# Expert MLP stage: token-major gate and up projections, fp16 hidden split with tensor-engine transposes, typed fp16 weight store, and a new PSUM and semaphore layout

A Trainium2 kernel in raw Bass, reviewed for correctness before it was run.

## The reference

~~~python
import numpy as np
import jax
import jax.numpy as jnp
def _softmax(x, axis=-1):
    return jax.nn.softmax(x, axis=axis)
def _gelu(x):
    return jax.nn.gelu(x, approximate=True)
def _silu(x):
    return jax.nn.silu(x)
def _sigmoid(x):
    return jax.nn.sigmoid(x)
def _layernorm(x, axis=-1, eps=1e-05):
    m = jnp.mean(x, axis=axis, keepdims=True)
    v = jnp.var(x, axis=axis, keepdims=True)
    return (x - m) / jnp.sqrt(v + eps)
def _scatter_add(tgt, idx, src, axis=0):
    return tgt.at[idx].add(src)
def _segment_sum(src, seg, n):
    return jax.ops.segment_sum(src, seg, n)
kernel_name = 'mk_sandwich_d1_jaxref_r4_ddfb4d'
def setup_inputs(seed: int=0):
    np.random.seed(seed)
    _w = jnp.asarray
    def _L0_attn_setup():
        import jax, jax.numpy as jnp
        import numpy as np
        H = 256
        NH = 16
        HD = H // NH
        EPS = 1e-05
        def _attn_block(x, ln_gamma, ln_beta, W_qkv, b_qkv, W_out, b_out):
            B, S, _ = x.shape
            mu = jnp.mean(x, axis=-1, keepdims=True)
            var = jnp.mean(jnp.square(x - mu), axis=-1, keepdims=True)
            xn = (x - mu) / jnp.sqrt(var + EPS) * ln_gamma + ln_beta
            qkv = jnp.einsum('bsh,oh->bso', xn, W_qkv) + b_qkv
            qkv = qkv.reshape(B, S, 3, NH, HD).transpose(2, 0, 3, 1, 4)
            q, k, v = (qkv[0], qkv[1], qkv[2])
            scores = jnp.einsum('bhqd,bhkd->bhqk', q, k) / jnp.sqrt(jnp.asarray(HD, x.dtype))
            probs = jax.nn.softmax(scores, axis=-1)
            ctx = jnp.einsum('bhqk,bhkd->bhqd', probs, v)
            ctx = ctx.transpose(0, 2, 1, 3).reshape(B, S, H)
            out = jnp.einsum('bsh,oh->bso', ctx, W_out) + b_out
            return x + out
        key = jax.random.key(seed)
        ks = jax.random.split(key, 5)
        b_qkv = float(np.sqrt(6.0 / (H + 3 * H)))
        b_out = float(np.sqrt(6.0 / (H + H)))
        return {'hidden_states': jax.random.normal(ks[0], (2, 512, H), dtype=jnp.float32), 'ln_gamma': jnp.ones((H,), jnp.float32), 'ln_beta': jnp.zeros((H,), jnp.float32), 'W_qkv': jax.random.uniform(ks[1], (3 * H, H), jnp.float32, -b_qkv, b_qkv), 'b_qkv': jnp.zeros((3 * H,), jnp.float32), 'W_out': jax.random.uniform(ks[2], (H, H), jnp.float32, -b_out, b_out), 'b_out': jnp.zeros((H,), jnp.float32)}
    _L0_attn_in = _L0_attn_setup()
    def _L0_ffn_setup():
        import jax, jax.numpy as jnp
        import numpy as np
        TOP_K = 2
        key = jax.random.key(seed)
        k1, k2, k3, k4, k5 = jax.random.split(key, 5)
        B, S, D, F, E = (2, 256, 256, 512, 8)
        return {'x': jax.random.normal(k1, (B, S, D), dtype=jnp.float32), 'router_kernel_DE': jax.random.normal(k2, (D, E), dtype=jnp.float32) * 0.02, 'kernel_gating_EDF': jax.random.normal(k3, (E, D, F), dtype=jnp.float32) * 0.02, 'kernel_up_EDF': jax.random.normal(k4, (E, D, F), dtype=jnp.float32) * 0.02, 'kernel_down_EFD': jax.random.normal(k5, (E, F, D), dtype=jnp.float32) * 0.02}
    _L0_ffn_in = _L0_ffn_setup()
    _d = {'L0_attn_hidden_states': _L0_attn_in['hidden_states'], 'L0_attn_ln_gamma': _L0_attn_in['ln_gamma'], 'L0_attn_ln_beta': _L0_attn_in['ln_beta'], 'L0_attn_W_qkv': _L0_attn_in['W_qkv'], 'L0_attn_b_qkv': _L0_attn_in['b_qkv'], 'L0_attn_W_out': _L0_attn_in['W_out'], 'L0_attn_b_out': _L0_attn_in['b_out'], 'L0_ffn_router_kernel_DE': _L0_ffn_in['router_kernel_DE'], 'L0_ffn_kernel_gating_EDF': _L0_ffn_in['kernel_gating_EDF'], 'L0_ffn_kernel_up_EDF': _L0_ffn_in['kernel_up_EDF'], 'L0_ffn_kernel_down_EFD': _L0_ffn_in['kernel_down_EFD']}
    _x0 = _d['L0_attn_hidden_states']
    _d['L0_attn_hidden_states'] = jax.random.normal(jax.random.fold_in(jax.random.key(seed), 1), (16, 512, 256), dtype=_x0.dtype)
    del _x0
    return _d
def reference(L0_attn_hidden_states, L0_attn_ln_gamma, L0_attn_ln_beta, L0_attn_W_qkv, L0_attn_b_qkv, L0_attn_W_out, L0_attn_b_out, L0_ffn_router_kernel_DE, L0_ffn_kernel_gating_EDF, L0_ffn_kernel_up_EDF, L0_ffn_kernel_down_EFD):
    def _L0_attn_ref(hidden_states, ln_gamma, ln_beta, W_qkv, b_qkv, W_out, b_out):
        import jax, jax.numpy as jnp
        import numpy as np
        H = 256
        NH = 16
        HD = H // NH
        EPS = 1e-05
        def _attn_block(x, ln_gamma, ln_beta, W_qkv, b_qkv, W_out, b_out):
            B, S, _ = x.shape
            mu = jnp.mean(x, axis=-1, keepdims=True)
            var = jnp.mean(jnp.square(x - mu), axis=-1, keepdims=True)
            xn = (x - mu) / jnp.sqrt(var + EPS) * ln_gamma + ln_beta
            qkv = jnp.einsum('bsh,oh->bso', xn, W_qkv) + b_qkv
            qkv = qkv.reshape(B, S, 3, NH, HD).transpose(2, 0, 3, 1, 4)
            q, k, v = (qkv[0], qkv[1], qkv[2])
            scores = jnp.einsum('bhqd,bhkd->bhqk', q, k) / jnp.sqrt(jnp.asarray(HD, x.dtype))
            probs = jax.nn.softmax(scores, axis=-1)
            ctx = jnp.einsum('bhqk,bhkd->bhqd', probs, v)
            ctx = ctx.transpose(0, 2, 1, 3).reshape(B, S, H)
            out = jnp.einsum('bsh,oh->bso', ctx, W_out) + b_out
            return x + out
        return _attn_block(hidden_states, ln_gamma, ln_beta, W_qkv, b_qkv, W_out, b_out)
    def _L0_ffn_ref(x, router_kernel_DE, kernel_gating_EDF, kernel_up_EDF, kernel_down_EFD):
        import jax, jax.numpy as jnp
        import numpy as np
        TOP_K = 2
        E = router_kernel_DE.shape[-1]
        x = x.astype(jnp.float32)
        logits_BSE = jnp.einsum('BSD,DE->BSE', x, router_kernel_DE)
        probs_BSE = jax.nn.softmax(logits_BSE.astype(jnp.float32), axis=-1)
        weights_BSK, indices_BSK = jax.lax.top_k(probs_BSE, TOP_K)
        norm_weights_BSK = jax.nn.softmax(weights_BSK, axis=-1)
        one_hot_BSKE = jax.nn.one_hot(indices_BSK, num_classes=E, dtype=x.dtype)
        full_weights_BSE = jnp.sum(one_hot_BSKE * norm_weights_BSK[..., None], axis=2)
        gating_BSEF = jnp.einsum('BSD,EDF->BSEF', x, kernel_gating_EDF)
        act_BSEF = jax.nn.silu(gating_BSEF)
        up_BSEF = jnp.einsum('BSD,EDF->BSEF', x, kernel_up_EDF)
        fuse_BSEF = act_BSEF * up_BSEF
        down_BSED = jnp.einsum('BSEF,EFD->BSED', fuse_BSEF, kernel_down_EFD)
        out_BSD = jnp.einsum('BSED,BSE->BSD', down_BSED, full_weights_BSE)
        return out_BSD.astype(jnp.float32)
    x = L0_attn_hidden_states
    x = x + _layernorm(_L0_attn_ref(_layernorm(x, axis=-1), L0_attn_ln_gamma, L0_attn_ln_beta, L0_attn_W_qkv, L0_attn_b_qkv, L0_attn_W_out, L0_attn_b_out), axis=-1)
    x = x + _layernorm(_L0_ffn_ref(_layernorm(x, axis=-1), L0_ffn_router_kernel_DE, L0_ffn_kernel_gating_EDF, L0_ffn_kernel_up_EDF, L0_ffn_kernel_down_EFD), axis=-1)
    return x
_drawn_inputs = setup_inputs
def setup_inputs(seed=0):
    import zlib
    import numpy as np
    out = dict(_drawn_inputs(seed))
    spreads = {'L0_attn_ln_gamma': (1.0, 0.2),
     'L0_attn_ln_beta': (0.0, 0.1),
     'L0_attn_b_qkv': (0.0, 0.1),
     'L0_attn_b_out': (0.0, 0.1)}
    factors = {}
    for name, (base, spread) in spreads.items():
        noise = np.random.default_rng([zlib.crc32(name.encode()), seed]).standard_normal(out[name].shape)
        drawn = base * np.exp(spread * noise) if base else spread * noise
        out[name] = jnp.asarray(drawn.astype(out[name].dtype))
    for name, factor in factors.items():
        out[name] = (out[name] * factor).astype(out[name].dtype)
    return out
~~~

## The kernel before

This version passed the check below.

Parts that the change does not touch are left out, as marked.

~~~python
from contextlib import ExitStack
import concourse.bass as bass
from concourse import mybir
F32 = mybir.dt.float32
F32R = mybir.dt.float32r
F16 = mybir.dt.float16
I32 = mybir.dt.int32
U8 = mybir.dt.uint8
ALU = mybir.AluOpType
ACT = mybir.ActivationFunctionType
AX_X = mybir.AxisListType.X
P = 128
NH = 16
HD = 16
EPS = 1e-5
G = 4
HG = NH // G
VW = 32
KR = 96
KM = KR + 2
def split3(pe, out, stat_hi, stat_lo, mov_hi, mov_lo):
    n = len(stat_hi)
    for c in range(n):
# ... lines 24 to 31 left out
def prepare_weights(nc, W, w_qkv, b_qkv, w_out, b_out, gamma, beta, xn2_d, table_d, cleared):
    with ExitStack() as ctx:
        def sb(name, shape, dt=F32):
            return ctx.enter_context(nc.sbuf_tensor(name, shape, dt))
        def sem(name):
            return ctx.enter_context(nc.semaphore(name))
# ... lines 38 to 47 left out
        bank = [ctx.enter_context(nc.psum_tensor(f"prep_bank{i}", [P, 512], F32)) for i in range(2)]
# ... lines 49 to 59 left out
        T = xn2_d.shape[0] - P
# ... lines 61 to 66 left out
        with nc.Block() as block:
# ... lines 68 to 109 left out
            def _(pe):
# ... lines 111 to 120 left out
                for c in range(2):
                    last = nc.tensor.matmul(bank[0][:, 0:256], bv_wide[:, c, :], wo_t[:, c, :], start=(c == 0), stop=(c == 1))
                last.then_inc(bo_ready, 1)
            @block.scalar
            def _(act):
                act.wait_ge(loaded, 96)
                for n, (kind, o, c) in enumerate(jobs):
# ... lines 128 to 132 left out
                    else:
                        nc.scalar.activation(wo_t[:, c, cols], bank[n % 2][:, 0:P], ACT.Copy).then_inc(raw_done, 1)
                        nc.scalar.activation(W["wo_hi"][:, c, cols], bank[n % 2][:, 0:P], ACT.Copy).then_inc(hi_done, 1)
            @block.vector
            def _(dve):
                nc.vector.memset(zeros[:], 0.0).then_inc(zeros_ready, 1)
                dve.wait_ge(filler_step, 8)
                nc.vector.tensor_scalar(filler[:, :, :, 2], filler[:, :, :, 2], 511, None, ALU.bitwise_and).then_inc(filler_step, 1)
                nc.vector.tensor_scalar(dest_base[:], dest_base[:], 4, None, ALU.arith_shift_right).then_inc(filler_step, 1)
                dve.wait_ge(filler_step, 10)
                nc.vector.tensor_copy(dest_first[:], dest_base[:]).then_inc(filler_step, 1)
                dve.wait_ge(filler_step, 11)
                nc.vector.tensor_scalar(dest_first[:], dest_first[:], 512.0, float(KE * T), ALU.mult, ALU.add).then_inc(filler_step, 1)
                dve.wait_ge(filler_step, 12)
                nc.vector.tensor_scalar(filler[:, :, :, 2], filler[:, :, :, 2], dest_first[:], None, ALU.add).then_inc(filler_step, 1)
                dve.wait_ge(loaded, 96)
                nc.vector.tensor_tensor(wbeta[:], wq_in[:], beta_rows[:].unsqueeze(1).to_broadcast([P, 6, 256]), ALU.mult).then_inc(bias_step, 1)
# ... lines 150 to 155 left out
                for n, (kind, o, c) in enumerate(jobs):
                    dve.wait_ge(hi_done, n + 1)
                    cols = slice(o * P, (o + 1) * P)
                    if kind == "q":
                        nc.vector.scalar_tensor_tensor(out=W["wq_lo"][:, c, cols], in0=bank[n % 2][:, 0:P],
                                                       scalar=gamma_col[:, c:c + 1], in1=W["wq_hi"][:, c, cols].bitcast(F32),
                                                       op0=ALU.mult, op1=ALU.subtract).then_inc(lo_done, 1)
                    else:
                        nc.vector.tensor_tensor(W["wo_lo"][:, c, cols], bank[n % 2][:, 0:P],
                                                W["wo_hi"][:, c, cols].bitcast(F32), ALU.subtract).then_inc(lo_done, 1)
                dve.wait_ge(bo_ready, 1)
                nc.vector.tensor_tensor(W["bo"][:], bank[0][:, 0:256], bo_rows[:], ALU.add).then_inc(bo_done, 1)
                dve.wait_ge(bo_done, 1)
USES = [
# ... lines 170 to 184 left out
PER = {"mt": 4, "v": 2, "cx": 4, "zt": 2, "cn": 2, "qk": 4, "xt": 2, "out": 2, "lg": 1}
NB = 3
BANK = {(kind, i): n % NB for n, (_, kind, i, _) in enumerate(USES)}
def attention(nc, W, x, y_d, x2_d, xn2_d, lg_d, qk_d, mt_d, router, w_src, w_max):
    B = x.shape[0]
    with ExitStack() as ctx:
        def sb(name, shape, dt=F32):
            return ctx.enter_context(nc.sbuf_tensor("a_" + name, shape, dt))
        def sem(name):
            return ctx.enter_context(nc.semaphore("a_" + name))
# ... lines 195 to 225 left out
        misc = [ctx.enter_context(nc.psum_tensor(f"misc{i}", [P, 512], F32)) for i in range(NB)]
        sm = [ctx.enter_context(nc.psum_tensor(f"sm{i}", [P, 512], F32)) for i in range(2)]
        stp = [ctx.enter_context(nc.psum_tensor(f"stp{i}", [P, 512], F32)) for i in range(2)]
        cacc = ctx.enter_context(nc.psum_tensor("cacc", [P, 512], F32))
# ... lines 230 to 274 left out
        with nc.Block() as block:
# ... lines 276 to 480 left out
            def _(act):
                sc = nc.scalar
                def extra(b, kind, i, lag):
# ... lines 484 to 500 left out
                    elif kind == "ctx":
                        n = 4 * d + i
                        wait(act, pv_done, 4 * (n + 1))
                        wait(act, full["cx"], n - 1)
                        sc.activation(ctx_t[:, i % 2, :], cacc[:], ACT.Copy).then_inc(ctx_evac, 1)
                    elif kind == "cn":
                        wait(act, full["out"], 2 * d)
                        sc.activation(c_hi[:, i, :], bank[:], ACT.Copy).then_inc(cnh, 1)
                    elif kind == "xt":
                        wait(act, full["lg"], d)
                        sc.activation(x_t[:, i, :], bank[:], ACT.Copy).then_inc(free["xt"], 1)
                    elif kind == "lg":
                        wait(act, lg_out, 16 * d)
                        sc.activation(lgt[:], bank[0:8, :], ACT.Copy).then_inc(free["lg"], 1)
                    elif kind == "xn_hi":
                        wait(act, xn2_done, 4 * (d + 1))
                        wait(act, xn2_out, 16 * d)
                        sc.activation(xn_s[:, :, 0, :], xn2[:], ACT.Copy, scale=XS).then_inc(xn_hi, 1)
                    elif kind == "w_load":
                        load_w(i)
                    elif kind == "z":
                        wait(act, y_done, 4 * (d + 1))
                        wait(act, rstd[1], 6 * (d + 1))
                        wait(act, full["zt"], 2 * d)
                        for t in range(4):
                            sc.activation(z[:, t, :], y[:, t, :], ACT.Copy, scale=r2[:, t:t + 1]).then_inc(z_done, 1)
                def load_w(n):
                    if n < 12:
# ... lines 529 to 539 left out
                def body(b):
                    for s in range(16):
# ... lines 542 to 544 left out
                        for r in range(4):
                            if there(b, 0):
# ... lines 547 to 549 left out
                                wait(act, st_full, 4 * q + r + 1)
                                sc.activation(probs[:, j % 2, r, :], stp[r % 2][:], ACT.Exp, scale=HD ** -0.5).then_inc(exp_done, 1)
                            if r == 0:
                                for kind, i, lag in extras.get(s, []):
# ... lines 554 to 556 left out
            def _(dve):
# ... lines 558 to 565 left out
                def normal(k, dst, src, done):
                    for t in range(4):
                        ve.tensor_scalar(dst[:, t, :], src[:, t, :], st[k][:, t, 0:1], rs[k][:, t:t + 1],
                                         ALU.subtract, ALU.mult).then_inc(done, 1)
                def extra(b, kind, i, lag):
                    if not there(b, lag):
# ... lines 572 to 575 left out
                    if kind == "mt":
                        wait(dve, full["mt"], n + 1)
                        wait(dve, mt_w, 16 * (n - 1))
                        ve.tensor_scalar(mt[:, i % 2, 0, :], bank[0:16, 0:P], -1.0, None, ALU.mult).then_inc(mth, 1)
                        wait(dve, mth, n + 1)
                        ve.scalar_tensor_tensor(out=mt[:, i % 2, 1, :], in0=bank[0:16, 0:P], scalar=-1.0,
                                                in1=mt[:, i % 2, 0, :].bitcast(F32), op0=ALU.mult,
                                                op1=ALU.subtract).then_inc(free["mt"], 1)
                    elif kind == "cx":
                        wait(dve, full["cx"], n + 1)
                        wait(dve, full["cn"], 2 * d)
                        v = bank[:].rearrange("p (t h d) -> p t h d", t=4, h=HG)
                        ve.reciprocal(rsum[:].rearrange("p (t h) -> p t h", t=4), v[:, :, :, HD]).then_inc(recip, 1)
# ... lines 589 to 593 left out
                    elif kind == "zt":
                        wait(dve, zt_hi, 2 * d + i + 1)
                        ve.tensor_tensor(z_lo[:, i, :], bank[:], z_hi[:, i, :].bitcast(F32), ALU.subtract).then_inc(free["zt"], 1)
                    elif kind == "cn":
                        wait(dve, cnh, 2 * d + i + 1)
                        ve.tensor_tensor(c_lo[:, i, :], bank[:], c_hi[:, i, :].bitcast(F32), ALU.subtract).then_inc(free["cn"], 1)
                    elif kind == "qk":
                        wait(dve, qkh, n + 1)
                        col = (i % 2) * 2 + i // 2
                        ve.scalar_tensor_tensor(out=qk_lo[:, i, :], in0=bank[:], scalar=W["b_col"][:, col:col + 1],
                                                in1=qk_hi[:, i, :].bitcast(F32), op0=ALU.add,
                                                op1=ALU.subtract).then_inc(free["qk"], 1)
                    elif kind == "out":
                        wait(dve, full["out"], 2 * d + i + 1)
                        wait(dve, yp_done, d + 1)
                        wait(dve, x2_done, d)
# ... lines 610 to 620 left out
                    elif kind == "xn2":
                        wait(dve, rstd[4], 2 * (d + 1))
                        wait(dve, full["xt"], 2 * d)
                        wait(dve, xn_lo, d)
                        normal(4, xn2, x2, xn2_done)
                    elif kind == "xn_lo":
                        wait(dve, xn_hi, d + 1)
                        ve.scalar_tensor_tensor(out=xn_s[:, :, 1, :], in0=xn2[:], scalar=XS, in1=xn_s[:, :, 0, :],
                                                op0=ALU.mult, op1=ALU.subtract).then_inc(xn_lo, 1)
                    elif kind == "stats1":
                        wait(dve, x_in, 16 * (d + 1))
# ... lines 632 to 646 left out
                def body(b):
                    for s in range(16):
# ... lines 649 to 653 left out
                        for r in range(4):
                            if there(b, int(g >= 2)):
                                if j == 0 and r == 0:
                                    wait(dve, full["mt"], 4 * da + ga - 1)
                                wait(dve, sm_full, 64 * da + 16 * ga + 4 * j + r + 1)
                                ve.reduce_max(mx[:, ga % 2, 4 * j + r:4 * j + r + 1], sm[r % 2][:], AX_X).then_inc(max_done[r % 2], 1)
                            if r == 1:
                                for kind, i, lag in extras.get(s, []):
                                    extra(b, kind, i, lag)
                iterations(dve, body)
def shared(nc, ctx):
    def sb(name, shape, dt=F32):
        return ctx.enter_context(nc.sbuf_tensor(name, shape, dt))
    return {
        "wq_hi": sb("wq_hi", [P, 2, 768], F32R), "wq_lo": sb("wq_lo", [P, 2, 768], F32R),
        "wo_hi": sb("wo_hi", [P, 2, 256], F32R), "wo_lo": sb("wo_lo", [P, 2, 256], F32R),
        "b_col": sb("b_col", [P, 6]), "bo": sb("bo", [P, 256]),
        "v_aug": sb("v_aug", [P, 4, NH, VW]),
        "q_st": sb("q_st", [KM, G, HG, 512], F32R), "k_st": sb("k_st", [KM, G, HG, 512], F32R),
    }
E = 8
F = 512
KE = 2
WB = 3 * 1024 * 2
XS = 1024.0
U = 8
UP = 4
def tiles_of(T):
    n = KE * T // P + E - 1
    return -(-n // U) * U
def region(T):
    return -(-(T // P + E) // 16) * 16 * P
def route(nc, R, lg_d, table_d, T, w_loader, cleared):
    NT = T // P
    RT = region(T)
    with ExitStack() as ctx:
        def sb(name, shape, dt=F32):
            return ctx.enter_context(nc.sbuf_tensor("r_" + name, shape, dt))
        def sem(name):
            return ctx.enter_context(nc.semaphore("r_" + name))
# ... lines 694 to 714 left out
        bank = [ctx.enter_context(nc.psum_tensor(f"r_bank{i}", [P, 512], F32)) for i in range(3)]
        lg_in, const, turned = sem("lg_in"), sem("const"), sem("turned")
        step = sem("step")
        exp_in, exp_out = sem("exp_in"), sem("exp_out")
        hot_ready, counted = sem("hot_ready"), sem("counted")
        slots_ready, scattered = sem("slots_ready"), sem("scattered")
        w_in, w_hi, w_lo = sem("w_in"), sem("w_hi"), sem("w_lo")
        pay_clear, wm_turned, wm_diag, wm_wide, scaled = sem("pay_clear"), sem("wm_turned"), sem("wm_diag"), sem("wm_wide"), sem("scaled")
        wm = sb("wm", [P, 3])
        wm_col = sb("wm_col", [3, 1])
        diag = sb("diag", [3, 3])
        sbank = ctx.enter_context(nc.psum_tensor("r_sbank", [P, 512], F32))
        w_src, raw = w_loader
        parts = [(e, k) for e in range(E) for k in range(3)]
        def part_of(which, e, k):
            return R[which][:, e * WB + k * 2048:e * WB + (k + 1) * 2048].bitcast(F16)
        with nc.Block() as block:
            @block.sync
            def _(sp):
                sp.dma_start(lgs[:], lg_d).then_inc(lg_in, 16)
                for n, (e, k) in enumerate(parts):
                    if n >= 3:
                        sp.wait_ge(w_lo, n - 2)
                    if n:
                        sp.wait_ge(w_in, 16 * n)
                    sp.dma_start(raw[:, n % 3, :].rearrange("p (c f) -> p c f", c=2 if k < 2 else 4), w_src[k][e]).then_inc(w_in, 16)
            @block.gpsimd
            def _(pool):
                nc.gpsimd.memset(pay[:], 0).then_inc(pay_clear, 1)
                pool.wait_ge(pay_clear, 1)
                nc.gpsimd.memset(before[:], 1.0).then_inc(const, 1)
# ... lines 746 to 764 left out
                for t in range(NT):
                    for k in range(KE):
                        pool.indirect_dma_start(table_d, bass.IndirectOffsetOnAxis(ap=slot_i[:, t, k:k + 1], axis=0),
                                                pay[:, t, k, :], None).then_inc(scattered, 16)
                pool.wait_ge(scattered, 16 * NT * KE)
            @block.tensor
            def _(pe):
# ... lines 772 to 777 left out
                for t in range(NT):
                    last = nc.tensor.transpose(bank[0][:, t * E:(t + 1) * E], lgs[:, t * P:(t + 1) * P], R["ident"][0:E, 0:E])
                last.then_inc(turned, 1)
                pe.wait_ge(hot_ready, 1)
                pe.wait_ge(const, 3)
# ... lines 783 to 786 left out
            def _(act):
                def split_hi(n):
                    e, k = parts[n]
                    act.wait_ge(w_in, 16 * (n + 1))
                    nc.scalar.activation(part_of("hi", e, k), raw[:, n % 3, :], ACT.Copy, scale=R["w_scale"][:, k:k + 1]).then_inc(w_hi, 1)
                act.wait_ge(scaled, 1)
                act.wait_ge(exp_in, 1)
# ... lines 794 to 801 left out
            def _(dve):
# ... lines 803 to 812 left out
                def split_lo(n):
                    e, k = parts[n]
                    dve.wait_ge(w_hi, n + 1)
                    ve.scalar_tensor_tensor(out=part_of("lo", e, k), in0=raw[:, n % 3, :], scalar=R["w_scale"][:, k:k + 1],
                                            in1=part_of("hi", e, k), op0=ALU.mult, op1=ALU.subtract).then_inc(w_lo, 1)
                chain(ve.reduce_max(wm[:], R["w_max"][:].rearrange("p (k n) -> p k n", k=3), AX_X))
                ve.tensor_scalar(wm[:], wm[:], 2.0 ** -100, None, ALU.max).then_inc(wm_diag, 1)
                dve.wait_ge(wm_turned, 1)
                chain(ve.reduce_max(wm_col[:], sbank[0:3, 0:P], AX_X))
                ve.tensor_scalar(diag[:], R["ident"][0:3, 0:3], wm_col[:], None, ALU.mult).then_inc(wm_diag, 1)
                dve.wait_ge(wm_wide, 1)
                chain(ve.tensor_copy(wm[:], sbank[:, P:P + 3]))
# ... lines 825 to 832 left out
                chain(ve.tensor_tensor(R["y_scale2"][:], R["y_scale"][:], R["y_scale"][:], ALU.mult))
                ve.tensor_scalar(inv[:], inv[:], 2.0 ** 13, None, ALU.mult).then_inc(scaled, 1)
                dve.wait_ge(const, 10)
                chain(ve.tensor_copy(iota[:], iota_i[:]))
                dve.wait_ge(turned, 1)
                chain(ve.tensor_copy(logits[:].rearrange("p t e -> p (t e)"), bank[0][:, 0:NT * E]))
                chain(ve.reduce_max(col["m"][:], logits[:], AX_X))
                ve.tensor_tensor(work[:], logits[:], wide(col["m"][:]), ALU.subtract).then_inc(exp_in, 1)
                dve.wait_ge(exp_out, 1)
                chain(ve.reduce_sum(col["s"][:], prob[:], AX_X))
# ... lines 843 to 852 left out
                ve.tensor_tensor(both[:], hot[0][:], hot[1][:], ALU.add).then_inc(hot_ready, 1)
                ve.tensor_tensor(col["s"][:], col["p1"][:], col["p0"][:], ALU.subtract).then_inc(exp_in, 1)
                for n in range(4):
                    split_lo(n)
# ... lines 857 to 879 left out
                chain(ve.tensor_scalar(ntile[:], count, float(P - 1), None, ALU.add))
                chain(ve.tensor_copy(cnt_i[:], ntile[:]))
                chain(ve.tensor_scalar(cnt_i[:], cnt_i[:], 7, None, ALU.arith_shift_right))
                chain(ve.tensor_copy(ntile[:], cnt_i[:]))
                chain(ve.memset(tb[:, 0:1], 0.0))
                for e in range(1, E):
                    chain(ve.tensor_tensor(tb[:, e:e + 1], tb[:, e - 1:e], ntile[:, e - 1:e], ALU.add))
                chain(ve.tensor_scalar(jump[:], ntile[:], float(-P), float(RT), ALU.mult, ALU.add))
                chain(ve.memset(e_f[:], 0.0))
                it = iota[:, 2 * E:]
                chain(ve.tensor_scalar(off_f[:], it, float(P), None, ALU.mult))
                for e in range(1, E):
                    chain(ve.scalar_tensor_tensor(out=e_f[:], in0=it, scalar=tb[:, e:e + 1], in1=e_f[:], op0=ALU.is_ge, op1=ALU.add))
                    chain(ve.tensor_scalar(tmp_f[:], it, tb[:, e:e + 1], jump[:, e - 1:e], ALU.is_ge, ALU.mult))
                    chain(ve.tensor_tensor(off_f[:], off_f[:], tmp_f[:], ALU.add))
                chain(ve.tensor_scalar(R["tile_e"][:], e_f[:], float(WB), None, ALU.mult))
                chain(ve.tensor_copy(R["tile_off"][:], off_f[:]))
                for n in range(4, len(parts)):
                    split_lo(n)
                dve.wait_ge(w_lo, len(parts))
def experts(nc, R, table_d, xn2_d, pair_d, T):
    NTL = tiles_of(T)
    RT = region(T)
    with ExitStack() as ctx:
        def sb(name, shape, dt=F32):
            return ctx.enter_context(nc.sbuf_tensor("e_" + name, shape, dt))
        def sem(name):
            return ctx.enter_context(nc.semaphore("e_" + name))
        pair = sb("pair", [P, U, 4], I32)
        xg = sb("xg", [P, 4, 512], F16)
        x_t = sb("x_t", [P, 2, 512], F16)
        sg = sb("sg", [P, 2, F])
        h = sb("h", [P, 2, F])
        h_hi, h_lo = sb("h_hi", [P, 2, F], F16), sb("h_lo", [P, 2, F], F16)
        yw = sb("yw", [P, 4, 256])
        ident16 = sb("ident16", [P, P], F16)
        ps_x = [ctx.enter_context(nc.psum_tensor(f"ps_x{i}", [P, 512], F16)) for i in range(2)]
        ps_g = [ctx.enter_context(nc.psum_tensor(f"ps_g{i}", [P, 512], F32)) for i in range(2)]
        ps_u = [ctx.enter_context(nc.psum_tensor(f"ps_u{i}", [P, 512], F32)) for i in range(2)]
        ps_y = [ctx.enter_context(nc.psum_tensor(f"ps_y{i}", [P, 512], F32)) for i in range(2)]
        pair_in = [sem(f"pair_in{k}") for k in range(U)]
        x_in, stored = [sem(f"x_in{k}") for k in range(4)], [sem(f"stored{k}") for k in range(4)]
        xt_full, xt_free = sem("xt_full"), sem("xt_free")
        g_full, u_full, sg_done, h_done = sem("g_full"), sem("u_full"), sem("sg_done"), sem("h_done")
        passed, ident_done = sem("passed"), sem("ident_done")
        hh, hl = sem("hh"), sem("hl")
        y_full, yw_done = sem("y_full"), sem("yw_done")
        def wait(eng, s, value):
            if not (isinstance(value, int) and value <= 0):
                eng.wait_ge(s, value)
        def steps(eng, body):
            for k in range(U):
                body(k, k, 0)
            with eng.Fori(1, NTL // U - 1) as o:
                for k in range(U):
                    body(o * U + k, k, o)
            for k in range(U):
                body(NTL - U + k, k, NTL // U - 1)
        def no(i, past):
            return isinstance(i, int) and not 0 <= past < NTL
        with nc.Block() as block:
            @block.sync
            def _(sp):
                def body(i, k, o):
                    off = sp.value_load(R["tile_off"][0:1, bass.ds(i, 1)], min_val=0, max_val=E * RT - P)
                    wait(sp, stored[k % 4], 16 * (2 * o + k // 4 - 1))
                    sp.dma_start(pair[:, k, :], table_d[bass.ds(off, P), :]).then_inc(pair_in[k], 16)
                steps(sp, body)
            @block.gpsimd
            def _(pool):
                def gather(i, k, o):
# ... lines 951 to 953 left out
                    pool.indirect_dma_start(xg[:, k % 4, :], None, xn2_d,
                                            bass.IndirectOffsetOnAxis(ap=pair[:, k, 0:1], axis=0)).then_inc(x_in[k % 4], 16)
                def body(o):
                    i = o * U
                    for k in range(U):
# ... lines 959 to 962 left out
                        pool.indirect_dma_start(pair_d, bass.IndirectOffsetOnAxis(ap=pair[:, k, 2:3], axis=0),
                                                yw[:, k % 4, :], None).then_inc(stored[k % 4], 16)
                for k in range(3):
                    gather(k, k, 0)
                body(0)
                with pool.Fori(1, NTL // U - 1) as o:
                    body(o)
                body(NTL // U - 1)
                for k in range(4):
                    pool.wait_ge(stored[k], 16 * NTL // 4)
            @block.tensor
            def _(pe):
                te = nc.tensor
                def x_turn(i, k, o):
                    pe.wait_ge(x_in[k], 16 * (o + 1))
                    wait(pe, xt_free, i - 1)
                    for c in range(4):
                        last = te.transpose(ps_x[k % 2][:, c * P:(c + 1) * P], xg[:, k, c * P:(c + 1) * P], ident16[:])
                    last.then_inc(xt_full, 1)
                def weight(part, e, which, cols):
                    return R[part][:, bass.ds(e + 2 * (which * 1024 + cols.start), 2 * (cols.stop - cols.start))].bitcast(F16)
                def up(i, k):
                    e = pe.value_load(R["tile_e"][0:1, bass.ds(i, 1)], min_val=0, max_val=(E - 1) * WB)
                    pe.wait_ge(xt_free, i + 1)
                    for which, (ps, full, used) in enumerate(((ps_g, g_full, sg_done), (ps_u, u_full, h_done))):
                        wait(pe, used, i - 1)
                        for f in range(F // P):
                            out = ps[k % 2][:, f * P:(f + 1) * P]
                            for c in range(2):
                                x_hi, x_lo = (x_t[:, k % 2, (2 * a + c) * P:(2 * a + c + 1) * P] for a in range(2))
                                cols = slice(c * F + f * P, c * F + (f + 1) * P)
                                te.matmul(out, weight("hi", e, which, cols), x_hi, start=(c == 0), stop=False)
                                te.matmul(out, weight("hi", e, which, cols), x_lo, start=False, stop=False)
                                last = te.matmul(out, weight("lo", e, which, cols), x_hi, start=False, stop=(c == 1))
                        last.then_inc(full, 1)
                def down(i, k):
                    e = pe.value_load(R["tile_e"][0:1, bass.ds(i, 1)], min_val=0, max_val=(E - 1) * WB)
                    pe.wait_ge(hl, i + 1)
                    wait(pe, yw_done, i - 1)
                    out = ps_y[k % 2][:, 0:256]
                    for c in range(4):
                        hh_, hl_ = h_hi[:, k % 2, c * P:(c + 1) * P], h_lo[:, k % 2, c * P:(c + 1) * P]
                        cols = slice(c * 256, (c + 1) * 256)
                        te.matmul(out, hh_, weight("hi", e, 2, cols), start=(c == 0), stop=False)
                        te.matmul(out, hh_, weight("lo", e, 2, cols), start=False, stop=False)
                        last = te.matmul(out, hl_, weight("hi", e, 2, cols), start=False, stop=(c == 3))
                    last.then_inc(y_full, 1)
                def body(o):
                    i = o * UP
                    for k in range(UP):
                        if not no(i, i + k + 1 if isinstance(i, int) else 0):
                            x_turn(i + k + 1, (k + 1) % UP, o + (k + 1) // UP)
                        up(i + k, k)
                        if not no(i, i + k - 1 if isinstance(i, int) else 0):
                            down(i + k - 1, (k - 1) % UP)
                pe.wait_ge(ident_done, 1)
                x_turn(0, 0, 0)
                body(0)
                with pe.Fori(1, NTL // UP - 1) as o:
                    body(o)
                body(NTL // UP - 1)
                down(NTL - 1, UP - 1)
            @block.scalar
            def _(act):
                sc = nc.scalar
                def x_copy(i, k):
                    act.wait_ge(xt_full, i + 1)
                    wait(act, u_full, i - 1)
                    sc.activation(x_t[:, k % 2, :], ps_x[k % 2][:], ACT.Copy).then_inc(xt_free, 1)
                def weighted(i, k, o):
                    act.wait_ge(y_full, i + 1)
                    wait(act, stored[k % 4], 16 * (2 * o + k // 4))
                    sc.activation(yw[:, k % 4, :], ps_y[k % 2][:, 0:256], ACT.Copy,
                                  scale=pair[:, k, 1:2].bitcast(F32)).then_inc(yw_done, 1)
                def body(i, k, o):
                    if not no(i, i + 1 if isinstance(i, int) else 0):
                        x_copy(i + 1, (k + 1) % U)
                    act.wait_ge(g_full, i + 1)
                    wait(act, h_done, i - 1)
                    sc.activation(sg[:, k % 2, :], ps_g[k % 2][:], ACT.Silu, scale=R["g_scale"][:]).then_inc(sg_done, 1)
                    act.wait_ge(h_done, i + 1)
                    wait(act, y_full, i - 1)
                    sc.activation(h_hi[:, k % 2, :], h[:, k % 2, :], ACT.Copy).then_inc(hh, 1)
                    if not no(i, i - 1 if isinstance(i, int) else 0):
                        weighted(i - 1, (k - 1) % U, o if k else o - 1)
                x_copy(0, 0)
                steps(act, body)
                weighted(NTL - 1, U - 1, NTL // U - 1)
            @block.vector
            def _(dve):
                ve = nc.vector
                ve.tensor_copy(ident16[:], R["ident"][:]).then_inc(ident_done, 1)
                def body(i, k, o):
                    dve.wait_ge(u_full, i + 1)
                    dve.wait_ge(sg_done, i + 1)
                    wait(dve, hl, i - 1)
                    ve.scalar_tensor_tensor(out=h[:, k % 2, :], in0=ps_u[k % 2][:], scalar=R["u_scale"][:], in1=sg[:, k % 2, :],
                                            op0=ALU.mult, op1=ALU.mult).then_inc(h_done, 1)
                    dve.wait_ge(hh, i + 1)
                    ve.tensor_tensor(h_lo[:, k % 2, :], h[:, k % 2, :], h_hi[:, k % 2, :], ALU.subtract).then_inc(hl, 1)
                steps(dve, body)
def finish(nc, R, pair_d, x2_d, out, T):
    N, D = T // 512, 3
    with ExitStack() as ctx:
        def sb(name, shape, dt=F32):
            return ctx.enter_context(nc.sbuf_tensor("f_" + name, shape, dt))
        def sem(name):
            return ctx.enter_context(nc.semaphore("f_" + name))
        acc, xs = sb("acc", [P, D, KE, 4, 256]), sb("xs", [P, D, 4, 256])
        s, o = sb("s", [P, 2, 4, 256]), sb("o", [P, 2, 4, 256])
        raw, st, rs = sb("raw", [P, 2, 4, 6]), sb("st", [P, 2, 4, 2]), sb("rs", [P, 2, 4])
        nb = sb("nb", [P, 2, 4])
        acc_in, xs_in = [sem(f"acc_in{k}") for k in range(D)], [sem(f"xs_in{k}") for k in range(D)]
        out_done = [sem(f"out_done{k}") for k in range(2)]
        added, bn, agg, rstd, shift = sem("added"), sem("bn"), sem("agg"), sem("rstd"), sem("shift")
        normed, summed = sem("normed"), sem("summed")
        def rows(dram, i):
            return dram[i * 512:(i + 1) * 512, :].rearrange("(t p) h -> p t h", p=P)
        with nc.Block() as block:
# ... lines 1082 to 1092 left out
            def _(pool):
                def rstd_of(i):
# ... lines 1095 to 1101 left out
                    pool.wait_ge(rstd, 3 * i + 2)
                    nc.gpsimd.tensor_scalar(r_, r_, R["y_scale"][:], None, ALU.mult).then_inc(rstd, 1)
                def total(i):
                    pool.wait_ge(normed, 4 * (i + 1))
# ... lines 1106 to 1149 left out
def build(nc, x, gamma, beta, w_qkv, b_qkv, w_out, b_out, router, w_gate, w_up, w_down, out):
    B, S, H = x.shape
    T = B * S
    RT = region(T)
    def dram(name, shape, dt=F32):
        return nc.dram_tensor(name, shape, dt).ap()
# ... lines 1156 to 1161 left out
    with ExitStack() as outer:
        def sb(name, shape, dt=F32):
            return outer.enter_context(nc.sbuf_tensor(name, shape, dt))
        ident, neg_half = sb("ident", [P, P]), sb("neg_half", [P, 4])
        w_max = sb("w_max", [P, 12])
        w_src = [[w[e].rearrange("(c p) f -> p c f", p=P) for e in range(E)] for w in (w_gate, w_up, w_down)]
        cleared = outer.enter_context(nc.semaphore("cleared"))
        with ExitStack() as ctx:
            W = shared(nc, ctx)
            W["ident"], W["neg_half"] = ident, neg_half
            prepare_weights(nc, W, w_qkv, b_qkv, w_out, b_out, gamma, beta, xn2_d, table_d, cleared)
            attention(nc, W, x, y_d, x2_d, xn2_d, lg_d, qk_d, mt_d, router, w_src, w_max)
        with ExitStack() as ctx:
            def sc(name, shape, dt=F32):
                return ctx.enter_context(nc.sbuf_tensor(name, shape, dt))
            R = {"ident": ident, "neg_half": neg_half, "w_max": w_max,
                 "w_scale": sc("w_scale", [P, 3]), "g_scale": sc("g_scale", [P, 1]), "u_scale": sc("u_scale", [P, 1]),
                 "y_scale": sc("y_scale", [P, 1]), "y_scale2": sc("y_scale2", [P, 1]),
                 "hi": sc("we_hi", [P, E * WB], U8), "lo": sc("we_lo", [P, E * WB], U8),
                 "tile_e": sc("tile_e", [P, tiles_of(T)], I32), "tile_off": sc("tile_off", [P, tiles_of(T)], I32)}
            with ExitStack() as inner:
                raw = inner.enter_context(nc.sbuf_tensor("we_raw", [P, 3, 1024], F32))
                route(nc, R, lg_d, table_d, T, (w_src, raw), (cleared, clears(T) * 16))
            experts(nc, R, table_d, xn2_d, pair_d, T)
            finish(nc, R, pair_d, x2_d, out, T)
_INS = ["hidden_states", "ln_gamma", "ln_beta", "W_qkv", "b_qkv", "W_out", "b_out"]
_NAMES = ["L0_attn_" + n for n in _INS] + ["L0_ffn_router_kernel_DE", "L0_ffn_kernel_gating_EDF",
                                          "L0_ffn_kernel_up_EDF", "L0_ffn_kernel_down_EFD"]
def kernel(**inputs):
    import numpy as _np
    import concourse.bacc as _bacc
    from concourse import mybir as _mybir
    from concourse.bass_utils import run_bass_kernel_spmd as _run
    nc = _bacc.Bacc("TRN2", target_bir_lowering=False, num_devices=1)
    arrays, args = {}, []
    for name in _NAMES:
        a = _np.ascontiguousarray(inputs[name])
        arrays[f"in_{name}"] = a
        args.append(nc.dram_tensor(f"in_{name}", a.shape, _mybir.dt.from_np(a.dtype), kind="ExternalInput").ap())
    x = args[0]
    out = nc.dram_tensor("out", [x.shape[0] * x.shape[1], x.shape[2]], _mybir.dt.float32, kind="ExternalOutput").ap()
# ... lines 1203 to 1207 left out
~~~

## The change

The gate and up projections now hold the token tile as the stationary operand and stream 512 weight columns per matmul, so each needs six wide matmuls instead of twenty-four narrow ones. The hidden activations then come out token-major. They are split into fp16 high and low halves, transposed on the tensor engine through `ps_h`, copied to `h_t` and used by the down projection. The expert weights become plain fp16 tensors indexed in elements, and the scalar engine's work is staggered so that the transposes and the down projection of tile i-1 overlap the projections of tile i.

~~~diff
--- before.py
+++ after.py
@@ -4,9 +4,8 @@
 F32 = mybir.dt.float32
 F32R = mybir.dt.float32r
 F16 = mybir.dt.float16
 I32 = mybir.dt.int32
-U8 = mybir.dt.uint8
 ALU = mybir.AluOpType
 ACT = mybir.ActivationFunctionType
 AX_X = mybir.AxisListType.X
 P = 128
@@ -673,9 +672,9 @@
     }
 E = 8
 F = 512
 KE = 2
-WB = 3 * 1024 * 2
+WE = 3 * 1024
 XS = 1024.0
 U = 8
 UP = 4
 def tiles_of(T):
@@ -726,9 +725,9 @@
         sbank = ctx.enter_context(nc.psum_tensor("r_sbank", [P, 512], F32))
         w_src, raw = w_loader
         parts = [(e, k) for e in range(E) for k in range(3)]
         def part_of(which, e, k):
-            return R[which][:, e * WB + k * 2048:e * WB + (k + 1) * 2048].bitcast(F16)
+            return R[which][:, e * WE + k * 1024:e * WE + (k + 1) * 1024]
         with nc.Block() as block:
             @block.sync
             def _(sp):
                 sp.dma_start(lgs[:], lg_d).then_inc(lg_in, 16)
@@ -891,9 +890,9 @@
                 for e in range(1, E):
                     chain(ve.scalar_tensor_tensor(out=e_f[:], in0=it, scalar=tb[:, e:e + 1], in1=e_f[:], op0=ALU.is_ge, op1=ALU.add))
                     chain(ve.tensor_scalar(tmp_f[:], it, tb[:, e:e + 1], jump[:, e - 1:e], ALU.is_ge, ALU.mult))
                     chain(ve.tensor_tensor(off_f[:], off_f[:], tmp_f[:], ALU.add))
-                chain(ve.tensor_scalar(R["tile_e"][:], e_f[:], float(WB), None, ALU.mult))
+                chain(ve.tensor_scalar(R["tile_e"][:], e_f[:], float(WE), None, ALU.mult))
                 chain(ve.tensor_copy(R["tile_off"][:], off_f[:]))
                 for n in range(4, len(parts)):
                     split_lo(n)
                 dve.wait_ge(w_lo, len(parts))
@@ -909,21 +908,23 @@
         xg = sb("xg", [P, 4, 512], F16)
         x_t = sb("x_t", [P, 2, 512], F16)
         sg = sb("sg", [P, 2, F])
         h = sb("h", [P, 2, F])
-        h_hi, h_lo = sb("h_hi", [P, 2, F], F16), sb("h_lo", [P, 2, F], F16)
+        h_s = sb("h_s", [P, 2, 2, F], F16)
+        h_t = sb("h_t", [P, 2, 2, F], F16)
         yw = sb("yw", [P, 4, 256])
         ident16 = sb("ident16", [P, P], F16)
-        ps_x = [ctx.enter_context(nc.psum_tensor(f"ps_x{i}", [P, 512], F16)) for i in range(2)]
+        ps_x = ctx.enter_context(nc.psum_tensor("ps_x", [P, 2, 512], F16))
+        ps_h = ctx.enter_context(nc.psum_tensor("ps_h", [P, 2 * F], F16))
         ps_g = [ctx.enter_context(nc.psum_tensor(f"ps_g{i}", [P, 512], F32)) for i in range(2)]
         ps_u = [ctx.enter_context(nc.psum_tensor(f"ps_u{i}", [P, 512], F32)) for i in range(2)]
         ps_y = [ctx.enter_context(nc.psum_tensor(f"ps_y{i}", [P, 512], F32)) for i in range(2)]
         pair_in = [sem(f"pair_in{k}") for k in range(U)]
         x_in, stored = [sem(f"x_in{k}") for k in range(4)], [sem(f"stored{k}") for k in range(4)]
         xt_full, xt_free = sem("xt_full"), sem("xt_free")
         g_full, u_full, sg_done, h_done = sem("g_full"), sem("u_full"), sem("sg_done"), sem("h_done")
         passed, ident_done = sem("passed"), sem("ident_done")
-        hh, hl = sem("hh"), sem("hl")
+        h_hi, h_lo, ht_full, ht_done = sem("h_hi"), sem("h_lo"), sem("ht_full"), sem("ht_done")
         y_full, yw_done = sem("y_full"), sem("yw_done")
         def wait(eng, s, value):
             if not (isinstance(value, int) and value <= 0):
                 eng.wait_ge(s, value)
@@ -976,92 +977,110 @@
                 def x_turn(i, k, o):
                     pe.wait_ge(x_in[k], 16 * (o + 1))
                     wait(pe, xt_free, i - 1)
                     for c in range(4):
-                        last = te.transpose(ps_x[k % 2][:, c * P:(c + 1) * P], xg[:, k, c * P:(c + 1) * P], ident16[:])
+                        last = te.transpose(ps_x[:, k % 2, c * P:(c + 1) * P], xg[:, k, c * P:(c + 1) * P], ident16[:])
                     last.then_inc(xt_full, 1)
                 def weight(part, e, which, cols):
-                    return R[part][:, bass.ds(e + 2 * (which * 1024 + cols.start), 2 * (cols.stop - cols.start))].bitcast(F16)
-                def up(i, k):
-                    e = pe.value_load(R["tile_e"][0:1, bass.ds(i, 1)], min_val=0, max_val=(E - 1) * WB)
-                    pe.wait_ge(xt_free, i + 1)
-                    for which, (ps, full, used) in enumerate(((ps_g, g_full, sg_done), (ps_u, u_full, h_done))):
-                        wait(pe, used, i - 1)
-                        for f in range(F // P):
-                            out = ps[k % 2][:, f * P:(f + 1) * P]
-                            for c in range(2):
-                                x_hi, x_lo = (x_t[:, k % 2, (2 * a + c) * P:(2 * a + c + 1) * P] for a in range(2))
-                                cols = slice(c * F + f * P, c * F + (f + 1) * P)
-                                te.matmul(out, weight("hi", e, which, cols), x_hi, start=(c == 0), stop=False)
-                                te.matmul(out, weight("hi", e, which, cols), x_lo, start=False, stop=False)
-                                last = te.matmul(out, weight("lo", e, which, cols), x_hi, start=False, stop=(c == 1))
-                        last.then_inc(full, 1)
+                    return R[part][:, bass.ds(e + (which * 1024 + cols.start), cols.stop - cols.start)]
+                def project(i, k, e, which, ps, full, used):
+                    wait(pe, used, i - 1)
+                    out = ps[k % 2][:]
+                    for c in range(2):
+                        x_hi, x_lo = (x_t[:, k % 2, (2 * a + c) * P:(2 * a + c + 1) * P] for a in range(2))
+                        cols = slice(c * F, (c + 1) * F)
+                        te.matmul(out, x_hi, weight("hi", e, which, cols), start=(c == 0), stop=False)
+                        te.matmul(out, x_lo, weight("hi", e, which, cols), start=False, stop=False)
+                        last = te.matmul(out, x_hi, weight("lo", e, which, cols), start=False, stop=(c == 1))
+                    last.then_inc(full, 1)
+                def h_turn(i, k):
+                    pe.wait_ge(h_lo, i + 1)
+                    wait(pe, ht_done, i)
+                    for a in range(2):
+                        for c in range(4):
+                            last = te.transpose(ps_h[:, a * F + c * P:a * F + (c + 1) * P], h_s[:, k % 2, a, c * P:(c + 1) * P], ident16[:])
+                    last.then_inc(ht_full, 1)
                 def down(i, k):
-                    e = pe.value_load(R["tile_e"][0:1, bass.ds(i, 1)], min_val=0, max_val=(E - 1) * WB)
-                    pe.wait_ge(hl, i + 1)
+                    e = pe.value_load(R["tile_e"][0:1, bass.ds(i, 1)], min_val=0, max_val=(E - 1) * WE)
+                    pe.wait_ge(ht_done, i + 1)
                     wait(pe, yw_done, i - 1)
                     out = ps_y[k % 2][:, 0:256]
                     for c in range(4):
-                        hh_, hl_ = h_hi[:, k % 2, c * P:(c + 1) * P], h_lo[:, k % 2, c * P:(c + 1) * P]
+                        hh_, hl_ = (h_t[:, k % 2, a, c * P:(c + 1) * P] for a in range(2))
                         cols = slice(c * 256, (c + 1) * 256)
                         te.matmul(out, hh_, weight("hi", e, 2, cols), start=(c == 0), stop=False)
-                        te.matmul(out, hh_, weight("lo", e, 2, cols), start=False, stop=False)
-                        last = te.matmul(out, hl_, weight("hi", e, 2, cols), start=False, stop=(c == 3))
+                        te.matmul(out, hl_, weight("hi", e, 2, cols), start=False, stop=False)
+                        last = te.matmul(out, hh_, weight("lo", e, 2, cols), start=False, stop=(c == 3))
                     last.then_inc(y_full, 1)
                 def body(o):
                     i = o * UP
                     for k in range(UP):
+                        past = not no(i, i + k - 1 if isinstance(i, int) else 0)
                         if not no(i, i + k + 1 if isinstance(i, int) else 0):
                             x_turn(i + k + 1, (k + 1) % UP, o + (k + 1) // UP)
-                        up(i + k, k)
-                        if not no(i, i + k - 1 if isinstance(i, int) else 0):
+                        e = pe.value_load(R["tile_e"][0:1, bass.ds(i + k, 1)], min_val=0, max_val=(E - 1) * WE)
+                        pe.wait_ge(xt_free, i + k + 1)
+                        project(i + k, k, e, 0, ps_g, g_full, sg_done)
+                        if past:
+                            h_turn(i + k - 1, (k - 1) % UP)
+                        project(i + k, k, e, 1, ps_u, u_full, h_done)
+                        if past:
                             down(i + k - 1, (k - 1) % UP)
                 pe.wait_ge(ident_done, 1)
                 x_turn(0, 0, 0)
                 body(0)
                 with pe.Fori(1, NTL // UP - 1) as o:
                     body(o)
                 body(NTL // UP - 1)
+                h_turn(NTL - 1, UP - 1)
                 down(NTL - 1, UP - 1)
             @block.scalar
             def _(act):
                 sc = nc.scalar
                 def x_copy(i, k):
                     act.wait_ge(xt_full, i + 1)
                     wait(act, u_full, i - 1)
-                    sc.activation(x_t[:, k % 2, :], ps_x[k % 2][:], ACT.Copy).then_inc(xt_free, 1)
+                    sc.activation(x_t[:, k % 2, :], ps_x[:, k % 2, :], ACT.Copy).then_inc(xt_free, 1)
                 def weighted(i, k, o):
                     act.wait_ge(y_full, i + 1)
                     wait(act, stored[k % 4], 16 * (2 * o + k // 4))
                     sc.activation(yw[:, k % 4, :], ps_y[k % 2][:, 0:256], ACT.Copy,
                                   scale=pair[:, k, 1:2].bitcast(F32)).then_inc(yw_done, 1)
+                def high(i, k):
+                    act.wait_ge(h_done, i + 1)
+                    wait(act, ht_full, i - 1)
+                    sc.activation(h_s[:, k % 2, 0, :], h[:, k % 2, :], ACT.Copy).then_inc(h_hi, 1)
                 def body(i, k, o):
+                    if not no(i, i - 1 if isinstance(i, int) else 0):
+                        high(i - 1, (k - 1) % U)
+                    if not no(i, i - 2 if isinstance(i, int) else 0):
+                        weighted(i - 2, (k - 2) % U, o if k >= 2 else o - 1)
                     if not no(i, i + 1 if isinstance(i, int) else 0):
                         x_copy(i + 1, (k + 1) % U)
                     act.wait_ge(g_full, i + 1)
                     wait(act, h_done, i - 1)
                     sc.activation(sg[:, k % 2, :], ps_g[k % 2][:], ACT.Silu, scale=R["g_scale"][:]).then_inc(sg_done, 1)
-                    act.wait_ge(h_done, i + 1)
-                    wait(act, y_full, i - 1)
-                    sc.activation(h_hi[:, k % 2, :], h[:, k % 2, :], ACT.Copy).then_inc(hh, 1)
-                    if not no(i, i - 1 if isinstance(i, int) else 0):
-                        weighted(i - 1, (k - 1) % U, o if k else o - 1)
                 x_copy(0, 0)
                 steps(act, body)
-                weighted(NTL - 1, U - 1, NTL // U - 1)
+                high(NTL - 1, U - 1)
+                for k in (U - 2, U - 1):
+                    weighted(NTL - U + k, k, NTL // U - 1)
             @block.vector
             def _(dve):
                 ve = nc.vector
                 ve.tensor_copy(ident16[:], R["ident"][:]).then_inc(ident_done, 1)
-                def body(i, k, o):
+                def hidden(i, k):
                     dve.wait_ge(u_full, i + 1)
                     dve.wait_ge(sg_done, i + 1)
-                    wait(dve, hl, i - 1)
+                    wait(dve, h_lo, i - 1)
                     ve.scalar_tensor_tensor(out=h[:, k % 2, :], in0=ps_u[k % 2][:], scalar=R["u_scale"][:], in1=sg[:, k % 2, :],
                                             op0=ALU.mult, op1=ALU.mult).then_inc(h_done, 1)
-                    dve.wait_ge(hh, i + 1)
-                    ve.tensor_tensor(h_lo[:, k % 2, :], h[:, k % 2, :], h_hi[:, k % 2, :], ALU.subtract).then_inc(hl, 1)
-                steps(dve, body)
+                    dve.wait_ge(h_hi, i + 1)
+                    ve.tensor_tensor(h_s[:, k % 2, 1, :], h[:, k % 2, :], h_s[:, k % 2, 0, :], ALU.subtract).then_inc(h_lo, 1)
+                    dve.wait_ge(ht_full, i + 1)
+                    wait(dve, y_full, i - 1)
+                    ve.tensor_copy(h_t[:, k % 2, :, :].rearrange("p a f -> p (a f)"), ps_h[:]).then_inc(ht_done, 1)
+                steps(dve, lambda i, k, o: hidden(i, k))
 def finish(nc, R, pair_d, x2_d, out, T):
     N, D = T // 512, 3
     with ExitStack() as ctx:
         def sb(name, shape, dt=F32):
@@ -1176,9 +1195,9 @@
                 return ctx.enter_context(nc.sbuf_tensor(name, shape, dt))
             R = {"ident": ident, "neg_half": neg_half, "w_max": w_max,
                  "w_scale": sc("w_scale", [P, 3]), "g_scale": sc("g_scale", [P, 1]), "u_scale": sc("u_scale", [P, 1]),
                  "y_scale": sc("y_scale", [P, 1]), "y_scale2": sc("y_scale2", [P, 1]),
-                 "hi": sc("we_hi", [P, E * WB], U8), "lo": sc("we_lo", [P, E * WB], U8),
+                 "hi": sc("we_hi", [P, E * WE], F16), "lo": sc("we_lo", [P, E * WE], F16),
                  "tile_e": sc("tile_e", [P, tiles_of(T)], I32), "tile_off": sc("tile_off", [P, tiles_of(T)], I32)}
             with ExitStack() as inner:
                 raw = inner.enter_context(nc.sbuf_tensor("we_raw", [P, 3, 1024], F32))
                 route(nc, R, lg_d, table_d, T, (w_src, raw), (cleared, clears(T) * 16))
~~~

## The check

The check is the build for the chip, then a run in the instruction-level simulator with its race detector on. The run must end, and the outputs must be finite and agree with the reference within bounds. The ways it can end:

A. it passes
B. a data race: two accesses to the same memory (SBUF, PSUM or DRAM) that nothing orders, a PSUM bank conflict among them
C. a semaphore race: a wait that different increments can meet, or an increment or clear that is not ordered with a wait and can change what the wait sees
D. deadlock or hang: instructions wait on each other for ever, whether the build finds the cycle, the simulator stops, or the run times out
E. NaN or inf turns up in an output or on the way
F. wrong values: finite, but they differ from the reference by more than the check allows
G. a read of memory that was never written or still holds another tile's data, or an access out of bounds
H. the build refuses the kernel: no space, an operand or instruction that the hardware rules do not allow, or a check of the builder such as low-precision accumulation
I. the chip stops the program with an error

## The review, before the run

**Sizes and indices.** `WE` counts fp16 elements. The largest expert offset is 7·3072 = 21504, and the last slice ends at 24576 = E·WE. `tile_e`, `part_of`, `weight` and both `max_val` bounds agree on this unit. SBUF grows by only 4 KiB per partition in this stage. PSUM is `ps_x` 1, `ps_h` 1, `ps_g` 2, `ps_u` 2 and `ps_y` 2, which is eight full banks.

**Maths.** `te.matmul(out, x_hi, weight(...))` gives [token, F] with the contraction over D chunk c, and 512 fp32 columns fill one bank. There is one start per group. The transposes put chunk c of half a at `a * F + c * P`, and `down` reads the same place. The three product terms of the split are kept. The scales are broadcast to every partition, so the changed layout does not matter to them.

**Buffers found safe, for tile i:**
- `h`: rewritten after `h_lo` ≥ i-1, which implies that the high copy of i-2 was read.
- `h_s`: `high` waits `ht_full` ≥ i-1, so `h_turn(i-2)` has finished. The low half waits `h_hi`.
- `ps_h`: `h_turn` waits `ht_done` ≥ i, so the single buffer has been drained.
- `h_t`: the copy waits `y_full` ≥ i-1, so `down(i-2)` has finished.
- `x_t`: `x_copy` waits `u_full` ≥ i-1, and the up projection is the last reader.
- `ps_g`, `ps_u`, `ps_y`, `sg`: each waits for the consumer of i-2.
- `yw` and `pair`: `weighted(i - 2, (k - 2) % U, o if k >= 2 else o - 1)` has the right trip number, and the tail covers both remaining tiles.

**Deadlock.** With T = 8192, NTL = 136. PE's iteration j is x_turn(j+1), gate(j), h_turn(j-1), up(j), down(j-1). ACT's is high(j-1), weighted(j-2), x_copy(j+1), silu(j). Walking j = 0 to 3, every wait is met by earlier work. `weighted(i)` needs tiles gathered through i+2, and the pool starts with three gathers. The peeled first and last trips match the counts.

**Semaphores.** Each new semaphore has one incrementing engine, in order, so no wait is ambiguous.

**Least trusted: `ps_x`.** It was two tensors and is now one, `[P, 2, 512]` fp16, exactly 2 KiB. Both slots therefore share one bank on all partitions. Merging them to make room for `ps_h` suggests that each old tensor occupied a bank of its own.

The guard is still the one for two separate slots: `x_turn(i)` does `wait(pe, xt_free, i - 1)`, which proves only that `x_copy(i-2)` is done. PE runs `x_turn(j+1)` before `pe.wait_ge(xt_free, i + k + 1)`, the wait that would prove `x_copy(j)` finished.

At the start, `x_turn(0)` raises `xt_full` to 1 and ACT begins `x_copy(0)` on slot 0. PE's next `x_turn(1)` has its `xt_free` wait skipped because the value is 0. It needs only `x_in[1]`, which does not depend on ACT. PE may then write slot 1 while ACT reads slot 0.

Later trips do not close the gap. Before `x_turn(j+1)`, PE has seen `h_lo` and `ht_done` ≥ j-1. These imply `high(j-2)`, which ACT issues before `x_copy(j)`. The `sg_done` value seen is j-2, also too old. Timing may separate the two in steady state, but no semaphore does.

The bytes are disjoint, but the Trainium skill's "PSUM — Partial Sum Buffer" page says a TensorE write and a ScalarE access in the same bank and quadrant collide even at different columns. Ordering must therefore be per bank: `x_turn(i)` would have to wait for `xt_free` ≥ i. The remaining doubt is whether the detector judges by bank, and whether the old pair already shared one.

Chances: A 37%, B 55%, C 1%, D 2%, E 0.5%, F 1.5%, G 1%, H 1.5%, I 0.5%.

Forecast: B

## The result

The version failed with a data race.

~~~text
PsumBankConflict: PSUM bank conflict (core 0): PE WRITE(ps_x) and the earlier Activation READ(ps_x) both use PSUM bank 0, partitions 0-31, and nothing orders them: the earlier instruction is Activation instruction #1447 and engine PE is only synchronized with Activation instructions through #1446. Two engines may not access one 2048-byte PSUM bank within the same 32-partition quadrant at the same time, reads included and whether or not their bytes overlap (here partitions 0-127 on Activation and 0-127 on PE): the bank is one single-ported RAM per partition and the hardware does not arbitrate. On trn2 the NEFF runs to completion and NRT reports TRAINIUM_NC_ERROR_TYPE_PSUM_COLLISION (NRT_EXEC_COMPLETED_WITH_ERR, code 1004), a colliding read can return corrupted data and a colliding Activation or DVE write is mostly dropped; measured for every pairing of a PE write, an Activation read or write and a DVE read or write in one block, clean across quadrants and across banks. Order the two with a semaphore wait, or put them on different banks. (neuron-cc's scheduler fences such pairs, in a pass concourse does not run; Tile serializes the accesses to each PSUM bank.)
Prior Instruction I-10000 : ACT Activation wait:S[e_xt_full]>=1 out=[dt.float16@e_x_t_set:[[1024, 128], [1, 512]]] in=[dt.float16@ps_x_set:[[1024, 128], [1, 512]], 0, 1, 0] func=ActivationFunctionType.Copy  update:S[e_xt_free]++1
Current Instruction I-8463 :  PE Matmult wait:S[e_x_in1]>=16 out=[dt.float16@ps_x_set+512:[[1024, 128], [1, 128]]] in=[dt.float16@e_ident16_set:[[128, 128], [1, 128]], dt.float16@e_xg_set+512:[[2048, 128], [1, 128]]] start_tensor_calc=True stop_tensor_calc=True is_transpose=True tile_size=(128, 128) tile_position=(0, 0) 
~~~

## The repair

A later version passed the same check. Against the failing version:

~~~diff
--- before.py
+++ after.py
@@ -970,19 +970,19 @@
                     body(o)
                 body(NTL // U - 1)
                 for k in range(4):
                     pool.wait_ge(stored[k], 16 * NTL // 4)
             @block.tensor
             def _(pe):
                 te = nc.tensor
                 def x_turn(i, k, o):
                     pe.wait_ge(x_in[k], 16 * (o + 1))
-                    wait(pe, xt_free, i - 1)
+                    wait(pe, xt_free, i)
                     for c in range(4):
                         last = te.transpose(ps_x[:, k % 2, c * P:(c + 1) * P], xg[:, k, c * P:(c + 1) * P], ident16[:])
                     last.then_inc(xt_full, 1)
                 def weight(part, e, which, cols):
                     return R[part][:, bass.ds(e + (which * 1024 + cols.start), cols.stop - cols.start)]
                 def project(i, k, e, which, ps, full, used):
                     wait(pe, used, i - 1)
                     out = ps[k % 2][:]
                     for c in range(2):
~~~

## Why

**The fault.** The change merges two PSUM tensors into one and keeps the guard that suited two. Before it, `ps_x` was a list of two `[P, 512]` fp16 tensors. Now it is `ctx.enter_context(nc.psum_tensor("ps_x", [P, 2, 512], F16))`. That is 2 · 512 · 2 = 2048 bytes per partition, exactly one bank. The two slots, chosen by `k % 2`, do not overlap in bytes, but they share a bank on all 128 partitions.

The transposes into `ps_x` are still guarded by `wait(pe, xt_free, i - 1)`. ACT raises `xt_free` once per `x_copy`, so a value of i-1 proves copies 0 to i-2 finished. That protects the bytes of the slot about to be rewritten. It says nothing about `x_copy(i-1)`, which reads the other slot of the same bank.

**How the message comes about.**
- The first transposes PE issues in `experts` are those of `x_turn(0, 0, 0)`, which write slot 0 and raise `xt_full` to 1.
- ACT's `x_copy(0, 0)` waits for `xt_full` ≥ 1 and reads slot 0. This is the tool's prior instruction, with `wait:S[e_xt_full]>=1` and an input at the start of `ps_x_set`.
- PE goes on to `body(0)`, whose first instructions come from `x_turn(1, 1, 0)`. Here i - 1 = 0, and the helper `wait` emits nothing for a value of 0 or less. The only wait left is `pe.wait_ge(x_in[k], 16 * (o + 1))`, that is `x_in[1]` ≥ 16.
- The current instruction matches: `wait:S[e_x_in1]>=16`, output at `ps_x_set+512`, 128 columns. That is slot 1, c = 0, the first of the four transposes.

Some lines of the gather that raises `x_in[1]` are left out, but by the report it brings no order with ACT's `x_copy(0)`: PE is synchronised with ACT only through the instruction before that copy, #1446 against #1447. The wait that would order them, `pe.wait_ge(xt_free, i + k + 1)`, stands after `x_turn` in the same trip.

The version before the change had the same `xt_free` guard and the same order of `x_turn(0)`, `x_turn(1)`, and it passed. That supports the reading that its two tensors lay in different banks. Their addresses are not shown.

**The repair.** The repair diff changes one line: `wait(pe, xt_free, i - 1)` becomes `wait(pe, xt_free, i)`. Now `x_turn(i)` starts only when copies 0 to i-1 are done, and `x_copy(i)` already waits for `xt_full` ≥ i+1. Transposes and copies therefore take strict turns on the bank, on every trip. This is a cure: it adds the missing order and suppresses no check.

It adds no cycle. In the trip that issues `x_turn(j+1)`, PE already waited for `xt_free` ≥ j+1 a few lines later; the repair asks for the same value earlier. The price is that the transposes of tile j+1 can no longer overlap the copy of tile j. The second slot then no longer buys overlap between these two steps; no timing is shown.

The fp16 weight store, the new projections, `ps_h`, `h_s` and `h_t` have no part in this fault. They stand unchanged in the version that passed.

**Not settled.** The tool reports one pair. That later trips of the failing version were also unordered is read from the printed waits, not seen in a run, and the pool's lines that gate the later gathers are left out.

## On a chip

It would be a real hazard on trn2, not only an objection of the checker. The Trainium skill's page "PSUM — Partial Sum Buffer" reports that a TensorE write overlapping a ScalarE read in one bank and quadrant raises `PSUM_COLLISION` even at disjoint columns, ends with status 1004 and mostly gives the reader wrong data, which here would be the tokens copied into `x_t`. Whether the two overlap in time on a given run depends on when the gather for `x_in[1]` lands, and no chip run is shown.

## The review in hindsight

The review was right, and it named the very pair that the tool reports: `x_copy(0)` on slot 0 against `x_turn(1)` on slot 1, with the `xt_free` wait skipped at value 0. The deciding step was computing the size of the merged tensor, "exactly 2 KiB", and then judging the old guard by bank instead of by byte. Its proposed order, `xt_free` ≥ i, is the repair.

One weakness is real. It left open "whether the old pair already shared one" and kept 37% on a pass. The printed code could have narrowed that doubt. The old PE program issues `x_turn(0, 0, 0)` and then `x_turn(1, ...)` under the same `wait(pe, xt_free, i - 1)`, and that version passed. If the old pair had shared a bank and the detector judged by bank, the old version would have failed at the same place. So under a bank-level detector the merge had to be the new element, and ending B of the check, which counts a PSUM bank conflict as a data race, spoke for such a detector.

## What to carry to other kernels

When PSUM tensors are merged or packed to free a bank, recompute which slots share a 2 KiB bank and 32-partition quadrant, and redo every guard at that grain. A double-buffer wait that lags by two trips can protect the bytes of a slot; two slots in one bank and quadrant that different engines access need at least the order of a single buffer, since even reads and writes at disjoint columns can collide. Check the first trips separately, because a helper that drops waits of zero or less leaves them without that guard.
